# A change to a kernel

A Trainium2 kernel in raw Bass. Each change is traced through the code before it is run; then its result is given, and at the end why.

## The inputs

From the reference program:

~~~python
kernel_name = 'mk_gnn_preln_d1_gnn_r8_49c34e'
_drawn_inputs = setup_inputs
def setup_inputs(seed: int=0):
    np.random.seed(seed)
    _w = jnp.asarray
    def _rec_inputs():
        import jax
        import jax.numpy as jnp
        _gk = jax.random.key(seed)
        x = -0.000202 + 1 * jax.random.normal(jax.random.fold_in(_gk, 1), (12500, 128), jnp.float32)
        _s = jax.random.randint(jax.random.fold_in(_gk, 2), (200000,), 0, 12500, jnp.int32)
        _d = jax.random.randint(jax.random.fold_in(_gk, 3), (200000,), 0, 12500, jnp.int32)
        _loop = jnp.arange(12500, dtype=jnp.int32)
        src = jnp.concatenate([_s, _d, _loop])
        dst = jnp.concatenate([_d, _s, _loop])
        _o = jnp.argsort(dst, stable=True)
        src = src[_o]
        dst = dst[_o]
        edge_attr_64 = 0.000155561 + 1.00019 * jax.random.normal(jax.random.fold_in(_gk, 11), (412500, 64), jnp.float32)
        return (x, src, dst, edge_attr_64)
    x, src, dst, edge_attr_64 = _rec_inputs()
    def _L0_gnn_setup():
        import jax, jax.numpy as jnp
        import numpy as np
        N_NODES, N_EDGES = (6250, 75000)
        NODE_DIM, EDGE_DIM = (128, 64)
        H, HD = (4, 32)
        key = jax.random.key(seed)
        k = jax.random.split(key, 6)
        node_features = jax.random.normal(k[0], (N_NODES, NODE_DIM), jnp.float32)
        edge_indices = jax.random.randint(k[1], (2, N_EDGES), 0, N_NODES, jnp.int32)
        edge_features = jax.random.normal(k[2], (N_EDGES, EDGE_DIM), jnp.float32)
        W_node = jax.random.normal(k[3], (H * HD, NODE_DIM), jnp.float32) / np.sqrt(NODE_DIM).astype(np.float32)
        W_edge = jax.random.normal(k[4], (H * HD, EDGE_DIM), jnp.float32) / np.sqrt(EDGE_DIM).astype(np.float32)
        a = jax.random.normal(k[5], (H, 3 * HD), jnp.float32)
        return {'node_features': node_features, 'edge_indices': edge_indices, 'edge_features': edge_features, 'W_node': W_node, 'W_edge': W_edge, 'a': a}
    _L0_gnn_all = _L0_gnn_setup()
    _L0_gnn_in = {k: v for k, v in _L0_gnn_all.items() if k in ('W_node', 'W_edge', 'a')}
    del _L0_gnn_all
    return {'x': x, 'src': src, 'dst': dst, 'edge_attr_64': edge_attr_64, 'L0_gnn_W_node': _L0_gnn_in['W_node'], 'L0_gnn_W_edge': _L0_gnn_in['W_edge'], 'L0_gnn_a': _L0_gnn_in['a']}
def setup_inputs(seed=0):
    import zlib
    import numpy as np
    out = dict(_drawn_inputs(seed))
    spreads = {}
    factors = {}
    for name, (base, spread) in spreads.items():
        noise = np.random.default_rng([zlib.crc32(name.encode()), seed]).standard_normal(out[name].shape)
        drawn = base * np.exp(spread * noise) if base else spread * noise
        out[name] = jnp.asarray(drawn.astype(out[name].dtype))
    for name, factor in factors.items():
        out[name] = (out[name] * factor).astype(out[name].dtype)
    return out
~~~

## The kernel

This version passes the check below. Parts that the changes do not touch are left out, as marked.

~~~python
import concourse.bass as bass
from concourse import mybir
from contextlib import ExitStack
P = 128
N = 12500
E = 412500
D = 128
H = 4
HD = 32
K = 64
W = 98
NP = P * W
T = 3224
KB = 13
BLOCKS = T // KB
PAIRS2 = BLOCKS // 2
SLOTS = 4
HB = HD + 1
VAL = H * HB
ROW = VAL + H
COL = KB + 1
CL = 512
CE = P * T // CL
SENTINEL = 16000
BIG = 2.0 ** 126
EPS = 1e-5
NG = 7
STEPS = W // NG
UN = 8
ITERS = BLOCKS // UN
RING = 8
PIECES = 8
PT = T // PIECES
COUNTS = (0, 2, 4, 7, 12, 20, 29, 38, 47, 56, 65, 74, 83, 92, 99)
Q = 32
GW = P + Q
def graph_attention_kernel(nc, x, x_t, src, dstf, dst16, lasts, ends, first, ea, w_node, w_node_t, a_blk, we2,
                           ident_c, centre_c, cols_c, out):
    fp32, bf16, i32, i16 = mybir.dt.float32, mybir.dt.bfloat16, mybir.dt.int32, mybir.dt.int16
    ALU = mybir.AluOpType
    ACT = mybir.ActivationFunctionType
    ds = bass.ds
    rows = nc.dram_tensor("rows_scratch", [NP, ROW], fp32).ap()
    tnode_d = nc.dram_tensor("tnode_scratch", [NP, H], fp32).ap()
    rest_d = nc.dram_tensor("rest_scratch", [NP, 1], fp32).ap()
    tdst_d = nc.dram_tensor("tdst_scratch", [P * T + NP, H], fp32).ap()
    state_d = nc.dram_tensor("state_scratch", [P * T + 1, ROW], fp32).ap()
    ctx = ExitStack()
    with ctx:
        def sb(name, shape, dt):
            return ctx.enter_context(nc.sbuf_tensor(name, shape, dt))
        def ps(name, cols):
            return ctx.enter_context(nc.psum_tensor(name, [P, cols], fp32))
        def sem(name):
            return ctx.enter_context(nc.semaphore(name))
        big = sb("big", [P, T * H], fp32)
        td = big[:, :].rearrange("p (t h) -> p t h", h=H)
        hT = big[:, 0:NP]
        xr = big[:, 0:NP].rearrange("p (w d) -> p w d", d=D)
        idx = sb("idx", [P, 2, SLOTS * KB], i32)
        slots = sb("slots", [P, SLOTS * KB, ROW], fp32)
        V = sb("V", [P, 2, ROW * COL], fp32)
        R = sb("R", [P, 2, KB, ROW], fp32)
        eab = sb("eab", [P, 2, KB * P], fp32)
        pen = sb("pen", [P, BLOCKS, H, COL], bf16)
        pen_a = sb("pen_a", [P, T], bf16)
        att = sb("att", [P, H * COL], fp32)
        z = sb("z", [P, H * KB], fp32)
        z2 = sb("z2", [P, H * KB], fp32)
        dm = sb("dm", [P, H * KB], fp32)
        D1 = sb("D1", [P, 2, H * KB], fp32)
        D2 = sb("D2", [P, 2, H * COL], fp32)
        w_att = sb("w_att", [P, 4 * GW], fp32)
        ae_t = sb("ae_t", [P, KB * Q], fp32)
# ... lines 75 to 109 left out
        assert UN % (2 * SLOTS) == 0 and BLOCKS % UN == 0 and T % PIECES == 0
# ... lines 111 to 122 left out
        A = ps("A", 2048)
        ps_ae = [ps("ae0", 512), ps("ae1", 512)]
        ps_w = ps("wexp", 512)
        ps_x = ps("extra", 512)
        a_all = A[:, 0:VAL * COL]
        w_exp = [ps_w[:, 0:H * KB], ps_x[:, 0:H * KB]]
        var_p = [ps_x[:, 0:W // 2], ps_w[:, 0:W // 2]]
        centred = [A[:, k * 1024:k * 1024 + NG * P] for k in range(2)]
        WE = D + 2 * H
# ... lines 132 to 147 left out
        idx_dma = [sem(f"idx_dma{k}") for k in range(2)]
        ea_dma = [sem(f"ea_dma{k}") for k in range(2)]
        gather_dma = [sem(f"gather_dma{k}") for k in range(SLOTS)]
        store_dma = [sem(f"store_dma{k}") for k in range(2)]
        ae_done, ae_taken, d_ready, w_ready, a_ready, val_done, scanned, copied = (
            sem("ae_done"), sem("ae_taken"), sem("d_ready"), sem("w_ready"), sem("a_ready"), sem("val_done"),
            sem("scanned"), sem("copied"))
# ... lines 155 to 161 left out
        block = ctx.enter_context(nc.Block())
        def after(eng, s, v):
            if not (isinstance(v, int) and v <= 0):
                eng.wait_ge(s, v)
        def loop(eng, body):
            for q in range(UN):
                body(0, q)
            with eng.Fori(1, ITERS) as it:
                for q in range(UN):
                    body(it, q)
        EB = ITERS * UN
        hk = lambda a: a.rearrange("p (h t) -> p h t", h=H)
        vcols = lambda k: V[:, k, :].rearrange("p (c t) -> p c t", t=COL)
        mcols = lambda k: V[:, k, VAL * COL:ROW * COL]
        def tail_views():
            f = {}
            o = 0
            def take(n, parts=P):
                nonlocal o
                a = v_tail[0:parts, o:o + n]
                o += n
                return a
            f["pk"], f["pm"] = take(VAL), take(VAL)
            f["pw"], f["mk"] = take(P), take(P)
            f["mf"], f["e1"], f["e2"], f["sf"] = take(P + 1), take(P), take(P), take(P + 1)
            f["nm"] = take(P)
            assert o <= ROW * COL
            r0 = R[:, 0, :, :].rearrange("p a b -> p (a b)")
            q = 0
            def more(n, parts=P):
                nonlocal q
                a = r0[0:parts, q:q + n]
                q += n
                return a
            f["mf4"], f["g1"], f["g2"], f["sf4"] = more(P + 1, H), more(P, H), more(P, H), more(P + 1, H)
            f["cf"] = more(ROW)
            f["fx"] = more(3 * H)
            f["em"] = [more(NG * H).rearrange("p (w h) -> p w h", h=H) for _ in range(2)]
            f["tmp"] = more(VAL)
            f["den"] = more(H)
            f["dg"] = more(NG * H)
            assert q <= KB * ROW
            return f
        @block.sync
        def _(sp):
# ... lines 207 to 211 left out
            for g in range(STEPS):
                sp.dma_start(hT[:, g * NG * P:(g + 1) * NG * P], x_t[:, g * NG * P:(g + 1) * NG * P]).then_inc(loaded_x[g], 16)
            sp.dma_start(dst_s, dstf).then_inc(loaded_dst, 16)
            sp.dma_start(ends_s[:, :], ends).then_inc(loaded_ends, 16)
            sp.dma_start(first_i[:, :], first).then_inc(loaded_ends, 16)
# ... lines 217 to 219 left out
            sp.dma_start(idx[:, 0, :], src[:, 0:SLOTS * KB]).then_inc(idx_dma[0], 16)
# ... lines 221 to 224 left out
            for g in range(STEPS):
                sp.wait_ge(rows_ready, g + 1)
                sp.dma_start(rows.rearrange("(p w) r -> p w r", p=P)[:, g * NG:(g + 1) * NG, :], row_t[g % 2]).then_inc(rows_stored[g % 2], 16)
                if g == 6:
                    sp.wait_ge(tdst_filled, 64)
# ... lines 230 to 239 left out
            def store(b, k):
                sp.wait_ge(copied, b + 1)
                sp.dma_start(state_rows[:, ds(b * (KB * ROW), KB * ROW)], R[:, k, :, :].rearrange("p t r -> p (t r)")).then_inc(store_dma[k], 16)
            def body(it, q):
                i = it * UN + q
                if q % SLOTS == 0:
                    j = it * 2 + q // SLOTS
                    after(sp, gather_dma[SLOTS - 1], j * (16 * KB))
                    sp.dma_start(idx[:, 1 - q // SLOTS, :], src[:, ds(j * (SLOTS * KB) + SLOTS * KB, SLOTS * KB)]).then_inc(idx_dma[1 - q // SLOTS], 16)
                if q % 2 == 0:
                    d = it * (UN // 2) + q // 2
                    sp.wait_ge(ae_done, d + 1)
                    sp.dma_start(eab[:, q // 2 % 2, :], ea[ds(d * P + 2 * P, P), :]).then_inc(ea_dma[q // 2 % 2], 16)
                store(i, q % 2)
            loop(sp, body)
            sp.wait_ge(d_ready, EB)
            for k in range(2):
                sp.wait_ge(store_dma[k], 16 * (BLOCKS // 2))
# ... lines 258 to 267 left out
        def _(pool):
            def gather(buf, table, index, done):
                pool.indirect_dma_start(buf, None, table, bass.IndirectOffsetOnAxis(ap=index, axis=0)).then_inc(done, 16)
            def scatter(table, index, buf, done):
                pool.indirect_dma_start(table, bass.IndirectOffsetOnAxis(ap=index, axis=0), buf, None).then_inc(done, 16)
# ... lines 273 to 283 left out
            for g in range(STEPS):
                pool.wait_ge(put_ready, 1 if g < STEPS - 1 else 2)
                pool.wait_ge(rows_ready, g + 1)
                for n in range(NG):
                    k = g * NG + n
                    scatter(tdst_d[:, :], put_i[:, k:k + 1], tnode[:, k, :], scattered)
            pool.wait_ge(loaded_ends, 32)
            pool.wait_ge(tnode_stored, 16)
            gather(t_first[:, :], tnode_d[:, :], first_i[:, 0:1], first_dma)
            for k in range(2):
                pool.wait_ge(rows_stored[k], 16 * (STEPS // 2))
            def body(it, q):
                s = q % SLOTS
                if s == 0:
                    pool.wait_ge(idx_dma[q // SLOTS], it * 16 + 16)
                after(pool, val_done, it * UN + q - SLOTS + 1)
                pool.sem_inc(slots_taken, 1)
                for j in range(KB):
                    gather(slots[:, s * KB + j, :], rows[:, :], idx[:, q // SLOTS, s * KB + j:s * KB + j + 1], gather_dma[s])
            loop(pool, body)
            pool.wait_ge(rest_stored, 16)
            gather(x_first[:, :], x[:, :], first_i[:, 0:1], first_dma)
            gather(rest_first[:, :], rest_d[:, :], first_i[:, 0:1], first_dma)
            pool.wait_ge(flags_done, 1)
            pool.wait_ge(zero_stored, 16)
            for k in range(2):
                pool.wait_ge(store_dma[k], 16 * (BLOCKS // 2))
            pool.wait_ge(val_done, BLOCKS)
            gather(s_first[:, :], state_d[:, :], fe_i[:, 0:1], fix_gather)
            for g in range(STEPS):
                if g >= 7:
                    pool.wait_ge(group_done, g - 6)
                for n in range(NG):
                    k = g * NG + n
# ... lines 318 to 322 left out
        def _(act):
            act.wait_ge(half_done, 1)
            act.wait_ge(loaded_lasts, 32)
            def count_chunks(m):
                a, b = COUNTS[m], COUNTS[m + 1]
                for k in range(a, b):
                    nc.scalar.activation(junk_a[k % 9], last_b[:, :], ACT.Sign, bias=half_n[:, k:k + 1], scale=-1.0, accum_out=sgn[:, k:k + 1])
                act.drain()
                nc.scalar.activation(chunk_i[:, a:b], sgn[:, a:b], ACT.Copy, bias=CL / 2.0, scale=0.5).then_inc(chunk_ready, 1)
            def copy_weights():
                act.wait_ge(w_done, 1)
                act.wait_ge(consts, 1)
                nc.scalar.copy(w_ext[:, D:D + 2 * H], ps_x[:, 128:128 + 2 * H])
                for j in range(2):
                    last = nc.scalar.copy(w_att[j * K:(j + 1) * K, :].rearrange("p (a c) -> p a c", c=GW)[:, :, j * H:(j + 1) * H],
                                          ps_x[j * K:(j + 1) * K, 256:256 + H].rearrange("p (a c) -> p a c", a=1).broadcast_to([K, 4, H]))
                last.then_inc(w_copied, 1)
            def node_step(g):
                act.wait_ge(centre_done, g + 1)
                after(act, var_done, g - 1)
                nc.scalar.activation(sq[g % 2], centred[g % 2], ACT.Square)
                nc.scalar.activation(hT[:, g * NG * P:(g + 1) * NG * P], centred[g % 2], ACT.Relu).then_inc(squared, 1)
            def deviation(part):
                a, b = part * W // 2, (part + 1) * W // 2
                act.wait_ge(var_copied, part + 1)
                nc.scalar.activation(std[:, a:b], var_s[:, a:b], ACT.Sqrt).then_inc(std_done, 1)
# ... lines 349 to 356 left out
            deviation(1)
            act.wait_ge(pen_a_done, 1)
            act.wait_ge(pen_set, 1)
            for h in range(H):
                last = nc.scalar.activation(pen[:, :, h, 1:COL], pen_a[:, :].rearrange("p (b t) -> p b t", t=KB), ACT.Relu)
            last.then_inc(pen_done, 1)
            def body(it, q):
                i = it * UN + q
                v = q % 2
                act.wait_ge(d_ready, i + 1)
                after(act, val_done, i - 1)
                nc.scalar.activation(w_exp[v], D1[:, v, :], ACT.Exp).then_inc(w_ready, 1)
                after(act, scanned, i)
                nc.scalar.activation(a_all.rearrange("p (h v t) -> p h v t", h=H, v=HB),
                                     D2[:, v, :].rearrange("p (h a t) -> p h a t", h=H, a=1).broadcast_to([P, H, HB, COL]),
                                     ACT.Exp).then_inc(a_ready, 1)
            loop(act, body)
            act.wait_ge(mf_done, 1)
            f = tail_views()
            nc.scalar.activation(f["e1"], f["e1"], ACT.Exp)
            nc.scalar.activation(f["e2"], f["e2"], ACT.Exp)
            nc.scalar.activation(f["g1"], f["g1"], ACT.Exp)
            nc.scalar.activation(f["g2"], f["g2"], ACT.Exp).then_inc(fac_done, 1)
            act.wait_ge(fix_max, 1)
            nc.scalar.activation(f["fx"], f["fx"], ACT.Exp).then_inc(fix_exp, 1)
            for g in range(STEPS):
                act.wait_ge(get_dma[g], 16 * NG)
                after(act, group_done, g - 1)
                k = g * NG % 49
                nc.scalar.activation(f["em"][g % 2], slots[:, k:k + NG, VAL:ROW], ACT.Exp, scale=-1.0).then_inc(em_done, 1)
        @block.vector
        def _(dve):
# ... lines 389 to 393 left out
            nc.vector.memset(att[:, :], 0.0)
# ... lines 395 to 399 left out
            def count_within(k):
                dve.wait_ge(chunk_dma[k % RING], 16 * (k // RING + 1))
                nc.vector.tensor_scalar(junk_v[k % RING], ring[:, k % RING, :], cols[:, k:k + 1], None, ALU.is_lt, ALU.add,
                                        accum_out=within[:, k:k + 1]).then_inc(chunk_used, 1)
            def variance(part):
                a, b = part * W // 2, (part + 1) * W // 2
                dve.wait_ge(var_done, 7 * (part + 1))
                nc.vector.tensor_scalar(var_s[:, a:b], var_p[part], 1.0 / D, EPS, ALU.mult, ALU.add).then_inc(var_copied, 1)
# ... lines 408 to 434 left out
            def inverse_deviation():
                dve.wait_ge(std_done, 2)
                nc.vector.reciprocal(rstd[:, :], std[:, :])
                dve.drain()
                nc.vector.tensor_tensor(std[:, :], rstd[:, :], rstd[:, :], ALU.mult)
                dve.drain()
                nc.vector.tensor_tensor(std[:, :], std[:, :], var_s[:, :], ALU.mult)
                dve.drain()
                nc.vector.tensor_scalar(std[:, :], std[:, :], -0.5, 1.5, ALU.mult, ALU.add)
                dve.drain()
                nc.vector.tensor_tensor(rstd[:, :], rstd[:, :], std[:, :], ALU.mult)
                dve.drain()
            EARLY = W - NG
# ... lines 448 to 470 left out
            positions(EARLY, W, EARLY + 1)
            nc.vector.tensor_scalar(rest[:, :], deg[:, :], -1.0, float(E), ALU.mult, ALU.add).then_inc(rest_ready, 1)
            for g in range(1, STEPS):
                project_copy(g)
# ... lines 475 to 479 left out
            nc.vector.memset(pen[:, :, :, 0:1], -BIG).then_inc(pen_set, 1)
# ... lines 481 to 498 left out
            def targets(k):
                dve.wait_ge(td_dma[k], 16)
                a, b = k * PT, (k + 1) * PT
                if k == 0:
                    dve.wait_ge(first_dma, 16)
                    nc.vector.tensor_copy(td[:, 0, :], t_first[:, :])
                    dve.drain()
                for h in range(H):
                    nc.vector.tensor_tensor_scan(td[:, a:b, h], pen_a[:, a:b], td[:, a:b, h],
                                                 td[:, a - 1, h:h + 1] if k else -BIG, ALU.min, ALU.max)
            def logits(it, q):
                i = it * UN + q
                v = q % 2
                s = q % SLOTS
                if v == 0:
                    dve.wait_ge(ae_done, it * (UN // 2) + q // 2 + 1)
                    nc.vector.transpose(ae_t[:, :], ps_ae[q // 2 % 2][:, 0:KB * Q]).then_inc(ae_taken, 1)
                dve.wait_ge(gather_dma[s], it * (32 * KB) + 16 * KB * (q // SLOTS + 1))
                nc.vector.tensor_tensor(hk(z[:, :]), slots[:, s * KB:(s + 1) * KB, VAL:ROW].rearrange("p t h -> p h t"),
                                        td[:, ds(i * KB, KB), :].rearrange("p t h -> p h t"), ALU.add)
                dve.drain()
                nc.vector.tensor_tensor(hk(z2[:, :]), hk(z[:, :]),
                                        ae_t[:, :].rearrange("p (t c) -> p c t", c=Q)[:, v * H:(v + 1) * H, :], ALU.add)
                dve.drain()
                nc.vector.scalar_tensor_tensor(hk(att[:, :])[:, :, 1:COL], hk(z2[:, :]), 0.2, hk(z2[:, :]), ALU.mult, ALU.max)
                dve.drain()
                nc.vector.tensor_tensor_scan(mcols(v), pen[:, ds(i, 1), :, :].rearrange("p a h t -> p (a h t)"), att[:, :], 0.0, ALU.min, ALU.max)
                dve.drain()
                after(dve, a_ready, i - 1)
                nc.vector.tensor_tensor(hk(D1[:, v, :]), hk(att[:, :])[:, :, 1:COL], hk(mcols(v))[:, :, 1:COL], ALU.subtract)
                nc.vector.tensor_tensor(hk(dm[:, :]), hk(mcols(v))[:, :, 0:KB], hk(mcols(v))[:, :, 1:COL], ALU.subtract)
                nc.vector.tensor_copy(hk(att[:, :])[:, :, 0:1], hk(mcols(v))[:, :, KB:COL])
                dve.drain()
                nc.vector.scalar_tensor_tensor(hk(D2[:, v, :])[:, :, 1:COL], pen[:, ds(i, 1), :, 1:COL].rearrange("p a h t -> p (a h) t"),
                                               -BIG, hk(dm[:, :]), ALU.add, ALU.add)
                dve.drain().then_inc(d_ready, 1)
            def sums(b, k, s, fresh):
                dve.wait_ge(w_ready, b + 1)
                v4 = vcols(k)[:, 0:VAL, :].rearrange("p (h v) t -> p h v t", h=H)
                nc.vector.tensor_tensor(v4[:, :, :, 1:COL],
                                        slots[:, s * KB:(s + 1) * KB, 0:VAL].rearrange("p t (h v) -> p h v t", h=H),
                                        w_exp[k].rearrange("p (h a t) -> p h a t", h=H, a=1).broadcast_to([P, H, HB, KB]),
                                        ALU.mult).then_inc(val_done, 1)
                if fresh:
                    nc.vector.memset(vcols(k)[:, 0:VAL, 0:1], 0.0)
                else:
                    nc.vector.tensor_copy(vcols(k)[:, 0:VAL, 0:1], vcols(1 - k)[:, 0:VAL, KB:COL])
                dve.drain()
                dve.wait_ge(a_ready, b + 1)
                nc.vector.tensor_tensor_scan(V[:, k, 0:VAL * COL], a_all, V[:, k, 0:VAL * COL], 0.0, ALU.mult, ALU.add).then_inc(scanned, 1)
# ... lines 549 to 551 left out
            def body(it, q):
                logits(it, q)
                sums(it * UN + q, q % 2, q % SLOTS, isinstance(it, int) and q == 0)
                dve.drain()
                after(dve, store_dma[q % 2], it * (8 * UN) + 16 * (q // 2))
                nc.vector.tensor_copy(R[:, q % 2, :, :], vcols(q % 2)[:, :, 1:COL].rearrange("p c t -> p t c")).then_inc(copied, 1)
                if isinstance(it, int) and q < PIECES - 1:
                    targets(q + 1)
# ... lines 560 to 562 left out
            endc = vcols(1)[:, :, KB:COL].rearrange("p c a -> p (c a)")
            hv = lambda a: a.rearrange("p (h v) -> p h v", h=H)
            wide = lambda a, n: a.rearrange("p (h b) -> p h b", b=1).broadcast_to([P, H, n])
            nc.vector.tensor_copy(hv(f["pk"][:, 0:D]), hv(endc[:, 0:VAL])[:, :, 0:HD])
            nc.vector.tensor_copy(f["pk"][:, D:VAL].rearrange("p (h b) -> p h b", b=1), hv(endc[:, 0:VAL])[:, :, HD:HB])
            nc.vector.tensor_copy(hv(f["pm"][:, 0:D]), wide(endc[:, VAL:ROW], HD))
            nc.vector.tensor_copy(f["pm"][:, D:VAL], endc[:, VAL:ROW])
            nc.vector.tensor_copy(f["pw"], flag[:, 3:4].broadcast_to([P, P]))
            dve.wait_ge(store_dma[0], 16 * (BLOCKS // 2))
# ... lines 572 to 650 left out
        def _(pe):
# ... lines 652 to 656 left out
            def centring(g):
                pe.wait_ge(loaded_x[g], 16)
                after(pe, squared, g - 1)
                for a, b in ((0, 512), (512, NG * P)):
                    last = mm(centred[g % 2][:, a:b], centre[:, :], hT[:, g * NG * P + a:g * NG * P + b], start=True, stop=True)
                last.then_inc(centre_done, 1)
# ... lines 663 to 672 left out
            for g in range(STEPS):
                after(pe, rows_ready, g)
                for a, b, bank in proj:
                    for n in range(a, b):
                        last = mm(bank[:, (n - a) * WE:(n - a + 1) * WE], hT[:, (g * NG + n) * P:(g * NG + n + 1) * P], w_ext[:, :],
                                  start=True, stop=True)
                last.then_inc(projected, 1)
            pe.wait_ge(rows_ready, STEPS)
            def body(it, q):
                if q % 2 == 0:
                    k = q // 2 % 2
                    pe.wait_ge(ea_dma[k], it * 32 + 16 * (q // 4 + 1))
                    after(pe, ae_taken, it * (UN // 2) + q // 2 - 1)
                    for a in range(4):
                        last = mm(ps_ae[k][:, 0:KB * Q], w_att[:, a * P:(a + 1) * P], eab[:, k, a * KB * Q:(a + 1) * KB * Q],
                                  start=a == 0, stop=a == 3)
                    last.then_inc(ae_done, 1)
            loop(pe, body)
            f = tail_views()
            pe.wait_ge(end_packed, 1)
            tp(ps_ae[0][:, 0:P], f["pk"][:, 0:D], ident[:, :])
            tp(ps_ae[0][:, P:2 * P], f["pm"][:, 0:D], ident[:, :])
# ... lines 695 to 701 left out
def kernel(**inputs):
# ... lines 703 to 707 left out
    src = _np.asarray(inputs["src"])
    dst = _np.asarray(inputs["dst"])
    ea = _np.asarray(inputs["edge_attr_64"])
    w_node = _np.asarray(inputs["L0_gnn_W_node"])
    w_edge = _np.asarray(inputs["L0_gnn_W_edge"])
    att = _np.asarray(inputs["L0_gnn_a"])
    f4 = _np.float32
    xp = _np.zeros((NP, D), f4)
    xp[:N] = x
    xt = xp.reshape(P, W, D).transpose(2, 1, 0).reshape(D, NP)
    srcp = _np.zeros(P * T, _np.int32)
# ... lines 719 to 721 left out
    dst2 = dstp.reshape(P, T)
    dst512 = dstp.reshape(CL, CE)
# ... lines 724 to 728 left out
    eap = _np.zeros((P * T, K), f4)
    eap[:E] = ea
    eat = eap.reshape(4, Q, PAIRS2, 2, KB, K).transpose(2, 3, 5, 0, 4, 1).reshape(PAIRS2 * P, KB * P)
    eat = _np.concatenate([eat, _np.zeros((2 * P, KB * P), f4)])
# ... lines 733 to 740 left out
    given = {
        "x": xp, "x_t": xt, "src": _np.concatenate([srcp.reshape(P, T), _np.zeros((P, SLOTS * KB), _np.int32)], axis=1), "dstf": dst2.astype(f4), "dst16": dst512.astype(_np.int16),
# ... lines 743 to 748 left out
    for name, a in given.items():
        a = _np.ascontiguousarray(a)
        arrays[f"in_{name}_dram"] = a
        args.append(nc.dram_tensor(f"in_{name}_dram", a.shape, _mybir.dt.from_np(a.dtype), kind="ExternalInput").ap())
    args.append(nc.dram_tensor("out_0_dram", (NP + P, D), _mybir.dt.float32, kind="ExternalOutput").ap())
# ... lines 754 to 757 left out
~~~

## The check

Each version is built for the chip and then run in the instruction-level simulator with its race detector on. The run must end, and the outputs must be finite and agree with the reference within bounds. A version can fail by a data race, a semaphore race, a deadlock, NaN or inf, wrong values, a read of memory that it has not written, or a refusal by the build. The simulator fills memory that was never written with NaN and refuses most reads of bytes that still belong to an earlier tile.

## Change 1, to the kernel above

~~~diff
--- before.py
+++ after.py
@@ -13,8 +13,9 @@
 T = 3224
 KB = 13
 BLOCKS = T // KB
-PAIRS2 = BLOCKS // 2
-SLOTS = 4
+PAIRS = BLOCKS // 2
+PB = 2 * KB
+PCOL = PB + 1
 HB = HD + 1
 VAL = H * HB
 ROW = VAL + H
@@ -26,8 +27,8 @@
 EPS = 1e-5
 NG = 7
 STEPS = W // NG
-UN = 8
-ITERS = BLOCKS // UN
+UP = 4
+ITERS = PAIRS // UP
 RING = 8
 PIECES = 8
 PT = T // PIECES
@@ -57,19 +58,23 @@
         td = big[:, :].rearrange("p (t h) -> p t h", h=H)
         hT = big[:, 0:NP]
         xr = big[:, 0:NP].rearrange("p (w d) -> p w d", d=D)
-        idx = sb("idx", [P, 2, SLOTS * KB], i32)
-        slots = sb("slots", [P, SLOTS * KB, ROW], fp32)
-        V = sb("V", [P, 2, ROW * COL], fp32)
-        R = sb("R", [P, 2, KB, ROW], fp32)
+        idx = sb("idx", [P, 2, 2 * PB], i32)
+        slots = sb("slots", [P, 2 * PB, ROW], fp32)
+        V = sb("V", [P, 2, VAL * COL], fp32)
+        R = sb("R", [P, 2, PB, ROW], fp32)
         eab = sb("eab", [P, 2, KB * P], fp32)
-        pen = sb("pen", [P, BLOCKS, H, COL], bf16)
+        pen = sb("pen", [P, PAIRS, H, PCOL], bf16)
+        pen_end = sb("pen_end", [P, 2, H, COL], bf16)
         pen_a = sb("pen_a", [P, T], bf16)
-        att = sb("att", [P, H * COL], fp32)
-        z = sb("z", [P, H * KB], fp32)
-        z2 = sb("z2", [P, H * KB], fp32)
-        dm = sb("dm", [P, H * KB], fp32)
-        D1 = sb("D1", [P, 2, H * KB], fp32)
-        D2 = sb("D2", [P, 2, H * COL], fp32)
+        att = sb("att", [P, H * PCOL], fp32)
+        att_end = sb("att_end", [P, H * COL], fp32)
+        M = sb("M", [P, 2, H * PCOL], fp32)
+        z = sb("z", [P, H * PB], fp32)
+        z2 = sb("z2", [P, H * PB], fp32)
+        dm = sb("dm", [P, H * PB], fp32)
+        D1 = sb("D1", [P, 2, H * PB], fp32)
+        D2 = sb("D2", [P, 2, H * 2 * COL], fp32)
+        D2_end = sb("D2_end", [P, 2, H * COL], fp32)
         w_att = sb("w_att", [P, 4 * GW], fp32)
         ae_t = sb("ae_t", [P, KB * Q], fp32)
         w_ext = sb("w_ext", [P, D + 2 * H], fp32)
@@ -107,7 +112,7 @@
         flag = sb("flag", [P, 8], fp32)
         fe_i = sb("fe_i", [P, 1], i32)
         fix_i = sb("fix_i", [P, 1], i32)
-        assert UN % (2 * SLOTS) == 0 and BLOCKS % UN == 0 and T % PIECES == 0
+        assert UP % 4 == 0 and PAIRS % UP == 0 and T % PIECES == 0
         slot_flat = slots[:, :, :].rearrange("p a b -> p (a b)")
         sq = [slot_flat[:, k * NG * P:(k + 1) * NG * P] for k in range(2)]
         row_t = [slot_flat[:, 2 * NG * P + k * NG * ROW:2 * NG * P + (k + 1) * NG * ROW].rearrange("p (w r) -> p w r", r=ROW)
@@ -125,7 +130,7 @@
         ps_w = ps("wexp", 512)
         ps_x = ps("extra", 512)
         a_all = A[:, 0:VAL * COL]
-        w_exp = [ps_w[:, 0:H * KB], ps_x[:, 0:H * KB]]
+        w_exp = [ps_w[:, 0:H * PB], ps_x[:, 0:H * PB]]
         var_p = [ps_x[:, 0:W // 2], ps_w[:, 0:W // 2]]
         centred = [A[:, k * 1024:k * 1024 + NG * P] for k in range(2)]
         WE = D + 2 * H
@@ -147,7 +152,8 @@
         td_dma = [sem(f"td_dma{k}") for k in range(PIECES)]
         idx_dma = [sem(f"idx_dma{k}") for k in range(2)]
         ea_dma = [sem(f"ea_dma{k}") for k in range(2)]
-        gather_dma = [sem(f"gather_dma{k}") for k in range(SLOTS)]
+        gather_dma = [sem(f"gather_dma{k}") for k in range(2)]
+        gather_end = [sem(f"gather_end{k}") for k in range(2)]
         store_dma = [sem(f"store_dma{k}") for k in range(2)]
         ae_done, ae_taken, d_ready, w_ready, a_ready, val_done, scanned, copied = (
             sem("ae_done"), sem("ae_taken"), sem("d_ready"), sem("w_ready"), sem("a_ready"), sem("val_done"),
@@ -164,15 +170,18 @@
             if not (isinstance(v, int) and v <= 0):
                 eng.wait_ge(s, v)
         def loop(eng, body):
-            for q in range(UN):
+            for q in range(UP):
                 body(0, q)
-            with eng.Fori(1, ITERS) as it:
-                for q in range(UN):
+            with eng.Fori(1, ITERS - 1) as it:
+                for q in range(UP):
                     body(it, q)
-        EB = ITERS * UN
+            for q in range(UP):
+                body(ITERS - 1, q)
+        def at_end(it, q):
+            return isinstance(it, int) and it == ITERS - 1 and q == UP - 1
+        STORES = [16 * (PAIRS // 2), 16 * (PAIRS // 2 + 1)]
         hk = lambda a: a.rearrange("p (h t) -> p h t", h=H)
         vcols = lambda k: V[:, k, :].rearrange("p (c t) -> p c t", t=COL)
-        mcols = lambda k: V[:, k, VAL * COL:ROW * COL]
         def tail_views():
             f = {}
             o = 0
@@ -185,7 +194,7 @@
             f["pw"], f["mk"] = take(P), take(P)
             f["mf"], f["e1"], f["e2"], f["sf"] = take(P + 1), take(P), take(P), take(P + 1)
             f["nm"] = take(P)
-            assert o <= ROW * COL
+            assert o <= VAL * COL
             r0 = R[:, 0, :, :].rearrange("p a b -> p (a b)")
             q = 0
             def more(n, parts=P):
@@ -217,7 +226,7 @@
             sp.wait_ge(zeroed, 1)
             sp.dma_start(state_d[P * T:P * T + 1, :], zero_row[:, :]).then_inc(zero_stored, 16)
             td_rows = tdst_d[0:P * T, :].rearrange("(p t) h -> p (t h)", p=P)
-            sp.dma_start(idx[:, 0, :], src[:, 0:SLOTS * KB]).then_inc(idx_dma[0], 16)
+            sp.dma_start(idx[:, 0, :], src[:, 0:2 * PB]).then_inc(idx_dma[0], 16)
             sp.wait_ge(filled, 1)
             for k in range(H):
                 sp.wait_ge(centre_done, 8 + k)
@@ -237,24 +246,26 @@
                 a, b = k * PT * H, (k + 1) * PT * H
                 sp.dma_start(big[:, a:b], td_rows[:, a:b]).then_inc(td_dma[k], 16)
             state_rows = state_d[0:P * T, :].rearrange("(p t) r -> p (t r)", p=P)
-            def store(b, k):
-                sp.wait_ge(copied, b + 1)
-                sp.dma_start(state_rows[:, ds(b * (KB * ROW), KB * ROW)], R[:, k, :, :].rearrange("p t r -> p (t r)")).then_inc(store_dma[k], 16)
             def body(it, q):
-                i = it * UN + q
-                if q % SLOTS == 0:
-                    j = it * 2 + q // SLOTS
-                    after(sp, gather_dma[SLOTS - 1], j * (16 * KB))
-                    sp.dma_start(idx[:, 1 - q // SLOTS, :], src[:, ds(j * (SLOTS * KB) + SLOTS * KB, SLOTS * KB)]).then_inc(idx_dma[1 - q // SLOTS], 16)
+                p = it * UP + q
                 if q % 2 == 0:
-                    d = it * (UN // 2) + q // 2
-                    sp.wait_ge(ae_done, d + 1)
-                    sp.dma_start(eab[:, q // 2 % 2, :], ea[ds(d * P + 2 * P, P), :]).then_inc(ea_dma[q // 2 % 2], 16)
-                store(i, q % 2)
+                    j = it * 2 + q // 2
+                    after(sp, gather_dma[1], j * (16 * PB))
+                    sp.dma_start(idx[:, 1 - q // 2, :], src[:, ds(j * (2 * PB) + 2 * PB, 2 * PB)]).then_inc(idx_dma[1 - q // 2], 16)
+                sp.wait_ge(ae_done, p + 1)
+                sp.dma_start(eab[:, q % 2, :], ea[ds(p * P + 2 * P, P), :]).then_inc(ea_dma[q % 2], 16)
+                if at_end(it, q):
+                    for v in range(2):
+                        sp.wait_ge(copied, p + 1 + v)
+                        a, b = (p * 2 + v) * (KB * ROW), (p * 2 + v + 1) * (KB * ROW)
+                        sp.dma_start(state_rows[:, a:b], R[:, 1, v * KB:(v + 1) * KB, :].rearrange("p t r -> p (t r)")).then_inc(store_dma[1], 16)
+                else:
+                    sp.wait_ge(copied, p + 1)
+                    sp.dma_start(state_rows[:, ds(p * (PB * ROW), PB * ROW)], R[:, q % 2, :, :].rearrange("p t r -> p (t r)")).then_inc(store_dma[q % 2], 16)
             loop(sp, body)
-            sp.wait_ge(d_ready, EB)
+            sp.wait_ge(d_ready, PAIRS + 1)
             for k in range(2):
-                sp.wait_ge(store_dma[k], 16 * (BLOCKS // 2))
+                sp.wait_ge(store_dma[k], STORES[k])
             for m in range(STEPS // 2):
                 a, b = m * 2 * NG, (m + 1) * 2 * NG
                 sp.dma_start(xr[:, a:b, :], x.rearrange("(p w) d -> p w d", p=P)[:, a:b, :]).then_inc(x_again[m], 16)
@@ -293,13 +304,13 @@
             for k in range(2):
                 pool.wait_ge(rows_stored[k], 16 * (STEPS // 2))
             def body(it, q):
-                s = q % SLOTS
-                if s == 0:
-                    pool.wait_ge(idx_dma[q // SLOTS], it * 16 + 16)
-                after(pool, val_done, it * UN + q - SLOTS + 1)
+                if q % 2 == 0:
+                    pool.wait_ge(idx_dma[q // 2], it * 16 + 16)
+                after(pool, val_done, it * (2 * UP) + 2 * q - 2)
                 pool.sem_inc(slots_taken, 1)
-                for j in range(KB):
-                    gather(slots[:, s * KB + j, :], rows[:, :], idx[:, q // SLOTS, s * KB + j:s * KB + j + 1], gather_dma[s])
+                for j in range(PB):
+                    k = q % 2 * PB + j
+                    gather(slots[:, k, :], rows[:, :], idx[:, q // 2, k:k + 1], gather_end[j // KB] if at_end(it, q) else gather_dma[q % 2])
             loop(pool, body)
             pool.wait_ge(rest_stored, 16)
             gather(x_first[:, :], x[:, :], first_i[:, 0:1], first_dma)
@@ -307,7 +318,7 @@
             pool.wait_ge(flags_done, 1)
             pool.wait_ge(zero_stored, 16)
             for k in range(2):
-                pool.wait_ge(store_dma[k], 16 * (BLOCKS // 2))
+                pool.wait_ge(store_dma[k], STORES[k])
             pool.wait_ge(val_done, BLOCKS)
             gather(s_first[:, :], state_d[:, :], fe_i[:, 0:1], fix_gather)
             for g in range(STEPS):
@@ -358,18 +369,39 @@
             act.wait_ge(pen_a_done, 1)
             act.wait_ge(pen_set, 1)
             for h in range(H):
-                last = nc.scalar.activation(pen[:, :, h, 1:COL], pen_a[:, :].rearrange("p (b t) -> p b t", t=KB), ACT.Relu)
+                nc.scalar.activation(pen_end[:, :, h, 1:COL], pen_a[:, T - PB:T].rearrange("p (b t) -> p b t", t=KB), ACT.Relu)
+                last = nc.scalar.activation(pen[:, :, h, 1:PCOL], pen_a[:, :].rearrange("p (b t) -> p b t", t=PB), ACT.Relu)
             last.then_inc(pen_done, 1)
+            def decay(d2):
+                nc.scalar.activation(a_all.rearrange("p (h v t) -> p h v t", h=H, v=HB),
+                                     d2.rearrange("p h (a t) -> p h a t", a=1).broadcast_to([P, H, HB, COL]), ACT.Exp).then_inc(a_ready, 1)
+            def copy_sums(k, v):
+                return nc.scalar.copy(R[:, k, v * KB:(v + 1) * KB, 0:VAL], vcols(v)[:, :, 1:COL].rearrange("p c t -> p t c"))
             def body(it, q):
-                i = it * UN + q
-                v = q % 2
-                act.wait_ge(d_ready, i + 1)
-                after(act, val_done, i - 1)
-                nc.scalar.activation(w_exp[v], D1[:, v, :], ACT.Exp).then_inc(w_ready, 1)
-                after(act, scanned, i)
-                nc.scalar.activation(a_all.rearrange("p (h v t) -> p h v t", h=H, v=HB),
-                                     D2[:, v, :].rearrange("p (h a t) -> p h a t", h=H, a=1).broadcast_to([P, H, HB, COL]),
-                                     ACT.Exp).then_inc(a_ready, 1)
+                p = it * UP + q
+                k = q % 2
+                if at_end(it, q):
+                    for v in range(2):
+                        act.wait_ge(d_ready, p + 1 + v)
+                        nc.scalar.activation(w_exp[1 - v][:, 0:H * KB], D1[:, 1 - v, 0:H * KB], ACT.Exp).then_inc(w_ready, 1)
+                        decay(hk(D2_end[:, v, :]))
+                        if v == 0:
+                            act.wait_ge(store_dma[1], 16 * (p // 2))
+                        nc.scalar.copy(R[:, 1, v * KB:(v + 1) * KB, VAL:ROW], hk(M[:, 1 - v, 0:H * COL])[:, :, 1:COL].rearrange("p h t -> p t h"))
+                        act.wait_ge(scanned, 2 * p + 1 + v)
+                        copy_sums(1, v).then_inc(copied, 1)
+                    return
+                act.wait_ge(d_ready, p + 1)
+                nc.scalar.activation(w_exp[k], D1[:, k, :], ACT.Exp).then_inc(w_ready, 1)
+                d2 = D2[:, k, :].rearrange("p (h v t) -> p h v t", h=H, v=2)
+                decay(d2[:, :, 0, :])
+                act.wait_ge(scanned, it * (2 * UP) + 2 * q + 1)
+                decay(d2[:, :, 1, :])
+                after(act, store_dma[k], it * (8 * UP) + 16 * (q // 2))
+                nc.scalar.copy(R[:, k, :, VAL:ROW], hk(M[:, k, :])[:, :, 1:PCOL].rearrange("p h t -> p t h"))
+                copy_sums(k, 0)
+                act.wait_ge(scanned, it * (2 * UP) + 2 * q + 2)
+                copy_sums(k, 1).then_inc(copied, 1)
             loop(act, body)
             act.wait_ge(mf_done, 1)
             f = tail_views()
@@ -391,6 +423,7 @@
             nc.vector.memset(ones[:, :], 1.0)
             nc.vector.memset(w_att[:, :], 0.0)
             nc.vector.memset(D2[:, :, :], -BIG)
+            nc.vector.memset(D2_end[:, :, :], -BIG)
             nc.vector.memset(att[:, :], 0.0)
             for k in range(2):
                 nc.vector.memset(row_t[k], 1.0)
@@ -477,6 +510,7 @@
             nc.vector.tensor_tensor(pick[:, :], pick[:, :], none_f[:, :], ALU.mult)
             dve.drain()
             nc.vector.scalar_tensor_tensor(get_i[:, :], cnt[:, 1:W + 1], -1.0, pick[:, :], ALU.add, ALU.add)
+            nc.vector.memset(pen_end[:, :, :, 0:1], -BIG)
             nc.vector.memset(pen[:, :, :, 0:1], -BIG).then_inc(pen_set, 1)
             dve.wait_ge(loaded_ends, 32)
             nc.vector.tensor_scalar(junk_w, dst_s, ends_s[:, 1:2], None, ALU.is_equal, ALU.add, accum_out=flag[:, 4:5])
@@ -506,69 +540,83 @@
                 for h in range(H):
                     nc.vector.tensor_tensor_scan(td[:, a:b, h], pen_a[:, a:b], td[:, a:b, h],
                                                  td[:, a - 1, h:h + 1] if k else -BIG, ALU.min, ALU.max)
-            def logits(it, q):
-                i = it * UN + q
-                v = q % 2
-                s = q % SLOTS
-                if v == 0:
-                    dve.wait_ge(ae_done, it * (UN // 2) + q // 2 + 1)
-                    nc.vector.transpose(ae_t[:, :], ps_ae[q // 2 % 2][:, 0:KB * Q]).then_inc(ae_taken, 1)
-                dve.wait_ge(gather_dma[s], it * (32 * KB) + 16 * KB * (q // SLOTS + 1))
-                nc.vector.tensor_tensor(hk(z[:, :]), slots[:, s * KB:(s + 1) * KB, VAL:ROW].rearrange("p t h -> p h t"),
-                                        td[:, ds(i * KB, KB), :].rearrange("p t h -> p h t"), ALU.add)
-                dve.drain()
-                nc.vector.tensor_tensor(hk(z2[:, :]), hk(z[:, :]),
-                                        ae_t[:, :].rearrange("p (t c) -> p c t", c=Q)[:, v * H:(v + 1) * H, :], ALU.add)
-                dve.drain()
-                nc.vector.scalar_tensor_tensor(hk(att[:, :])[:, :, 1:COL], hk(z2[:, :]), 0.2, hk(z2[:, :]), ALU.mult, ALU.max)
-                dve.drain()
-                nc.vector.tensor_tensor_scan(mcols(v), pen[:, ds(i, 1), :, :].rearrange("p a h t -> p (a h t)"), att[:, :], 0.0, ALU.min, ALU.max)
-                dve.drain()
-                after(dve, a_ready, i - 1)
-                nc.vector.tensor_tensor(hk(D1[:, v, :]), hk(att[:, :])[:, :, 1:COL], hk(mcols(v))[:, :, 1:COL], ALU.subtract)
-                nc.vector.tensor_tensor(hk(dm[:, :]), hk(mcols(v))[:, :, 0:KB], hk(mcols(v))[:, :, 1:COL], ALU.subtract)
-                nc.vector.tensor_copy(hk(att[:, :])[:, :, 0:1], hk(mcols(v))[:, :, KB:COL])
-                dve.drain()
-                nc.vector.scalar_tensor_tensor(hk(D2[:, v, :])[:, :, 1:COL], pen[:, ds(i, 1), :, 1:COL].rearrange("p a h t -> p (a h) t"),
-                                               -BIG, hk(dm[:, :]), ALU.add, ALU.add)
+            def logits(p, k, u, v, n, a, a_next, pen_u, d2):
+                h1 = lambda t, c: t[:, 0:H * c].rearrange("p (h t) -> p h t", h=H)
+                zv, z2v, m, av = h1(z, n), h1(z2, n), h1(M[:, u, :], n + 1), h1(a, n + 1)
+                nc.vector.tensor_tensor(zv, slots[:, k * PB + v * KB:k * PB + v * KB + n, VAL:ROW].rearrange("p t h -> p h t"),
+                                        td[:, ds(p * PB + v * KB, n), :].rearrange("p t h -> p h t"), ALU.add)
+                dve.drain()
+                ae = ae_t[:, :].rearrange("p (t c) -> p c t", c=Q)[:, v * H:v * H + n // KB * H, :].rearrange("p (b h) t -> p b h t", h=H)
+                halves = lambda t: t[:, 0:H * n].rearrange("p (h b t) -> p b h t", h=H, t=KB)
+                nc.vector.tensor_tensor(halves(z2), halves(z), ae, ALU.add)
+                dve.drain()
+                nc.vector.scalar_tensor_tensor(av[:, :, 1:n + 1], z2v, 0.2, z2v, ALU.mult, ALU.max)
+                dve.drain()
+                nc.vector.tensor_tensor_scan(M[:, u, 0:H * (n + 1)], pen_u.rearrange("p a h t -> p (a h t)"), a[:, 0:H * (n + 1)], 0.0, ALU.min, ALU.max)
+                dve.drain()
+                nc.vector.tensor_tensor(h1(D1[:, u, :], n), av[:, :, 1:n + 1], m[:, :, 1:n + 1], ALU.subtract)
+                nc.vector.tensor_tensor(h1(dm, n), m[:, :, 0:n], m[:, :, 1:n + 1], ALU.subtract)
+                nc.vector.tensor_copy(hk(a_next)[:, :, 0:1], m[:, :, n:n + 1])
+                dve.drain()
+                nc.vector.scalar_tensor_tensor(d2.rearrange("p (h b t) -> p h b t", h=H, t=COL)[:, :, :, 1:COL],
+                                               pen_u.rearrange("p a h t -> p (a h) t")[:, :, 1:n + 1].rearrange("p h (b t) -> p h b t", t=KB),
+                                               -BIG, h1(dm, n).rearrange("p h (b t) -> p h b t", t=KB), ALU.add, ALU.add)
                 dve.drain().then_inc(d_ready, 1)
-            def sums(b, k, s, fresh):
-                dve.wait_ge(w_ready, b + 1)
-                v4 = vcols(k)[:, 0:VAL, :].rearrange("p (h v) t -> p h v t", h=H)
-                nc.vector.tensor_tensor(v4[:, :, :, 1:COL],
-                                        slots[:, s * KB:(s + 1) * KB, 0:VAL].rearrange("p t (h v) -> p h v t", h=H),
-                                        w_exp[k].rearrange("p (h a t) -> p h a t", h=H, a=1).broadcast_to([P, H, HB, KB]),
-                                        ALU.mult).then_inc(val_done, 1)
+            def sums(k, v, w4, ready, fresh):
+                v4 = vcols(v).rearrange("p (h v) t -> p h v t", h=H)
+                a = k * PB + v * KB
+                nc.vector.tensor_tensor(v4[:, :, :, 1:COL], slots[:, a:a + KB, 0:VAL].rearrange("p t (h v) -> p h v t", h=H),
+                                        w4.rearrange("p h (a t) -> p h a t", a=1).broadcast_to([P, H, HB, KB]), ALU.mult).then_inc(val_done, 1)
                 if fresh:
-                    nc.vector.memset(vcols(k)[:, 0:VAL, 0:1], 0.0)
+                    nc.vector.memset(vcols(v)[:, :, 0:1], 0.0)
                 else:
-                    nc.vector.tensor_copy(vcols(k)[:, 0:VAL, 0:1], vcols(1 - k)[:, 0:VAL, KB:COL])
-                dve.drain()
-                dve.wait_ge(a_ready, b + 1)
-                nc.vector.tensor_tensor_scan(V[:, k, 0:VAL * COL], a_all, V[:, k, 0:VAL * COL], 0.0, ALU.mult, ALU.add).then_inc(scanned, 1)
+                    if v:
+                        dve.drain()
+                    nc.vector.tensor_copy(vcols(v)[:, :, 0:1], vcols(1 - v)[:, :, KB:COL])
+                dve.drain()
+                dve.wait_ge(a_ready, ready)
+                nc.vector.tensor_tensor_scan(V[:, v, :], a_all, V[:, v, :], 0.0, ALU.mult, ALU.add).then_inc(scanned, 1)
             dve.wait_ge(pen_done, 1)
             targets(0)
             dve.drain()
             def body(it, q):
-                logits(it, q)
-                sums(it * UN + q, q % 2, q % SLOTS, isinstance(it, int) and q == 0)
-                dve.drain()
-                after(dve, store_dma[q % 2], it * (8 * UN) + 16 * (q // 2))
-                nc.vector.tensor_copy(R[:, q % 2, :, :], vcols(q % 2)[:, :, 1:COL].rearrange("p c t -> p t c")).then_inc(copied, 1)
-                if isinstance(it, int) and q < PIECES - 1:
-                    targets(q + 1)
+                p = it * UP + q
+                k = q % 2
+                dve.wait_ge(ae_done, p + 1)
+                nc.vector.transpose(ae_t[:, :], ps_ae[k][:, 0:KB * Q]).then_inc(ae_taken, 1)
+                if at_end(it, q):
+                    for v in range(2):
+                        dve.wait_ge(gather_end[v], 16 * KB)
+                        logits(p, k, 1 - v, v, KB, att_end, att_end, pen_end[:, v:v + 1, :, :], D2_end[:, v, :])
+                        dve.wait_ge(w_ready, p + 1 + v)
+                        if v == 0:
+                            dve.wait_ge(copied, p)
+                        sums(k, v, hk(w_exp[1 - v][:, 0:H * KB]), 2 * p + 1 + v, False)
+                    return
+                dve.wait_ge(gather_dma[k], it * (16 * PB * UP // 2) + 16 * PB * (q // 2 + 1))
+                logits(p, k, k, 0, PB, att, att_end if isinstance(it, int) and it == ITERS - 1 and q == UP - 2 else att, pen[:, ds(p, 1), :, :], D2[:, k, :])
+                dve.wait_ge(w_ready, p + 1)
+                after(dve, copied, p)
+                for v in range(2):
+                    sums(k, v, hk(w_exp[k])[:, :, v * KB:(v + 1) * KB], it * (2 * UP) + 2 * q + 1 + v, isinstance(p, int) and p == 0 and v == 0)
+                if isinstance(p, int) and p < UP:
+                    for m in range(2 * q + 1, min(2 * q + 3, PIECES)):
+                        targets(m)
+                        dve.drain()
             loop(dve, body)
             dve.drain()
             f = tail_views()
-            endc = vcols(1)[:, :, KB:COL].rearrange("p c a -> p (c a)")
+            end_v = vcols(1)[:, :, KB:COL].rearrange("p c a -> p (c a)")
+            end_m = hk(M[:, 0, 0:H * COL])[:, :, KB:COL].rearrange("p h a -> p (h a)")
             hv = lambda a: a.rearrange("p (h v) -> p h v", h=H)
             wide = lambda a, n: a.rearrange("p (h b) -> p h b", b=1).broadcast_to([P, H, n])
-            nc.vector.tensor_copy(hv(f["pk"][:, 0:D]), hv(endc[:, 0:VAL])[:, :, 0:HD])
-            nc.vector.tensor_copy(f["pk"][:, D:VAL].rearrange("p (h b) -> p h b", b=1), hv(endc[:, 0:VAL])[:, :, HD:HB])
-            nc.vector.tensor_copy(hv(f["pm"][:, 0:D]), wide(endc[:, VAL:ROW], HD))
-            nc.vector.tensor_copy(f["pm"][:, D:VAL], endc[:, VAL:ROW])
+            dve.wait_ge(copied, PAIRS)
+            nc.vector.tensor_copy(hv(f["pk"][:, 0:D]), hv(end_v)[:, :, 0:HD])
+            nc.vector.tensor_copy(f["pk"][:, D:VAL].rearrange("p (h b) -> p h b", b=1), hv(end_v)[:, :, HD:HB])
+            nc.vector.tensor_copy(hv(f["pm"][:, 0:D]), wide(end_m, HD))
+            nc.vector.tensor_copy(f["pm"][:, D:VAL], end_m)
             nc.vector.tensor_copy(f["pw"], flag[:, 3:4].broadcast_to([P, P]))
-            dve.wait_ge(store_dma[0], 16 * (BLOCKS // 2))
+            dve.wait_ge(store_dma[0], STORES[0])
             nc.vector.memset(f["mf"], 0.0)
             nc.vector.memset(f["mf4"], 0.0)
             nc.vector.memset(f["sf"], 0.0)
@@ -679,14 +727,14 @@
                 last.then_inc(projected, 1)
             pe.wait_ge(rows_ready, STEPS)
             def body(it, q):
-                if q % 2 == 0:
-                    k = q // 2 % 2
-                    pe.wait_ge(ea_dma[k], it * 32 + 16 * (q // 4 + 1))
-                    after(pe, ae_taken, it * (UN // 2) + q // 2 - 1)
-                    for a in range(4):
-                        last = mm(ps_ae[k][:, 0:KB * Q], w_att[:, a * P:(a + 1) * P], eab[:, k, a * KB * Q:(a + 1) * KB * Q],
-                                  start=a == 0, stop=a == 3)
-                    last.then_inc(ae_done, 1)
+                k = q % 2
+                p = it * UP + q
+                pe.wait_ge(ea_dma[k], it * (8 * UP) + 16 * (q // 2 + 1))
+                after(pe, ae_taken, p - 1)
+                for a in range(4):
+                    last = mm(ps_ae[k][:, 0:KB * Q], w_att[:, a * P:(a + 1) * P], eab[:, k, a * KB * Q:(a + 1) * KB * Q],
+                              start=a == 0, stop=a == 3)
+                last.then_inc(ae_done, 1)
             loop(pe, body)
             f = tail_views()
             pe.wait_ge(end_packed, 1)
@@ -728,7 +776,7 @@
     ends[:-1, 3] = dst2[1:, 0]
     eap = _np.zeros((P * T, K), f4)
     eap[:E] = ea
-    eat = eap.reshape(4, Q, PAIRS2, 2, KB, K).transpose(2, 3, 5, 0, 4, 1).reshape(PAIRS2 * P, KB * P)
+    eat = eap.reshape(4, Q, PAIRS, 2, KB, K).transpose(2, 3, 5, 0, 4, 1).reshape(PAIRS * P, KB * P)
     eat = _np.concatenate([eat, _np.zeros((2 * P, KB * P), f4)])
     a_blk = _np.zeros((P, 3 * H), f4)
     for h in range(H):
@@ -739,7 +787,7 @@
     cols[:, W + 1] = _np.arange(P) * T
     cols[:, W + 2] = NP + _np.arange(P)
     given = {
-        "x": xp, "x_t": xt, "src": _np.concatenate([srcp.reshape(P, T), _np.zeros((P, SLOTS * KB), _np.int32)], axis=1), "dstf": dst2.astype(f4), "dst16": dst512.astype(_np.int16),
+        "x": xp, "x_t": xt, "src": _np.concatenate([srcp.reshape(P, T), _np.zeros((P, 2 * PB), _np.int32)], axis=1), "dstf": dst2.astype(f4), "dst16": dst512.astype(_np.int16),
         "lasts": dst512[:, -1].astype(f4).reshape(1, CL), "ends": ends, "first": dst2[:, 0:1], "ea": eat,
         "w_node": w_node, "w_node_t": w_node.T, "a_blk": a_blk, "we2": _np.concatenate([w_edge, w_edge], axis=1),
         "ident": _np.eye(P, dtype=f4), "centre": (_np.eye(P) - 1.0 / P).astype(f4), "cols": cols,
~~~

### Trace

1. Hunks in diff order.
   - Constants: PAIRS = 124, PB = 26, PCOL = 27, UP = 4, ITERS = 31.
   - SBUF: V loses its M part. R doubles. pen goes by pair. M, pen_end, att_end and D2_end are new.
   - w_exp has 104 columns in ps_w and ps_x.
   - Semaphores: gather_dma[2], gather_end[2].
   - `loop` peels its last trip; `at_end` and `STORES` are new.
   - SP: idx, eab and store bodies. Pool: gathers by pair. ACT: pen_end, decays, and the copies into R that DVE used to do.
   - DVE: memsets, logits, sums, body, tail reads. PE: one product per pair. Host: renames and the src padding.

2. Loop trips. BLOCKS = 248 and PAIRS = 124. `loop` runs it = 0, then `Fori(1, 30)` gives 1..29, then it = 30 as an int. The last pair is p = 123, k = 1, and `at_end` holds only there. In the Fori, `isinstance(p, int)` is false, so `fresh` and `targets` stay in the static trips. For p = 120..122, `p < UP` excludes targets.

3. Space. R grows by 2·13·136·4 = 14144 bytes. V falls from 15232 to 14784, pen from 27776 to 26784. M adds 864, pen_end, att_end and D2_end about 900, and the widened small buffers about 1.7 KB. The printed tensors come to roughly 180 KB of the about 208 KiB usable. Other allocations are in left-out lines, so the total cannot be formed. In PSUM, 132·14 = 1848 of A's 2048 columns are used and 104 fit in one bank.

4. Index buffers. At even q, SP waits for gather_dma[1] at j·416, j = it·2 + q//2, then reloads buffer 1−q//2. Block j−1 holds pairs 2j−2 and 2j−1. The count covers the odd pair, but does it cover the even one? SP's preceding body already waited `copied` ≥ 2j, which needs both pairs consumed. At it = 30, q = 2: j = 61, and odd pairs through 121 give 61·416. The src slice is 3224..3276, exactly the padding. Pool's idx_dma waits are 16 at it = 0 and 32 at it = 1, matched by the initial load plus one load per trip.

5. Slots. Pool at pair p waits val_done 2p−2, the number completed after pair p−2, the last user of that half. DVE waits `it * 832 + 416 * (q // 2 + 1)`; for p = 2 (it 0, q 2) that is 832 on gather_dma[0], the second even pair. For p = 122 it is 30·832 + 832 = 25792 = 62·416. Pair 123 uses gather_end[0] and [1], 13 gathers each, waited at 16·13. A later pair's increments cannot fill an earlier wait, since its gathers need that pair's val_done.

6. Edge products. PE waits ea_dma[k] at it·32 + 16(q//2+1): pair 0 needs 16, pair 5 needs 48, and the initial load plus SP's loads give that. It waits ae_taken p−1, the transpose of pair p−2 in the same bank. SP's last load reads rows 125·128 to 126·128, within the two padded blocks.

7. Logits shapes. For n = 26, z is (h, 26). `halves` splits it as (h b t) and matches ae's (b h) rows 0:8. For n = 13, rows v·4..v·4+4. The scan runs over 108 or 56 elements, pen_u and att alike. D2 has 112 columns as h, b, 14; columns 0 hold −BIG from the memset, so each half restarts from V's carried column. The second half's first decay is m[13]−m[14], right for a state relative to m[13].

8. Is att_end fully written before its scan, since it has no memset? Pair 122 (it = 30, q = 2) passes `att_end` as a_next and writes columns 0. `scalar_tensor_tensor(av[:, :, 1:n + 1], ...)` writes the rest. pen_end has memset column 0 and the two-block Relu, ordered by pen_set and pen_done.

9. ACT and DVE over A. At pair p, ACT's first decay follows d_ready p+1, raised by a drain after scan 2p. The second follows scanned 2p+1. DVE's scans wait a_ready 2p+1 and 2p+2. So reads and writes of A's banks never overlap. w_exp[k] is rewritten only after d_ready, behind DVE's earlier sums; at the end, w_exp[1] then w_exp[0], again each after d_ready.

10. Does removing `after(dve, a_ready, i - 1)` expose D1, D2 or M? ACT reads D1[k], D2[k] and M[k] for pair p before copied p+1. DVE waits `after(dve, copied, p)` in pair p+1 with value p+1, ahead of logits(p+2). At the end, v = 0 writes M[1] and D1[1], last read in pair 121, closed by the wait in pair 122. v = 1 writes M[0] and D1[0]; `dve.wait_ge(copied, p)` at v = 0 means pairs through 122 are complete.

11. V across engines. DVE overwrites V[0] and V[1] in pair p after copied ≥ p, so ACT's copies of pair p−1 have finished. ACT copies V[0] after scanned 2p+1 and V[1] after 2p+2. While ACT reads V[0], DVE only reads it too, for the carry, and the drain for v = 1 precedes that read.

12. R and stores. ACT waits store_dma[k] at it·32 + 16(q//2) = 16·(p//2), the earlier stores of that parity; at the end 16·61 for pairs 1..121. The Copy of columns 132:136 and the first sums copy precede `copy_sums(k, 1).then_inc(copied, 1)` on ACT, whose queue the Trainium skill's PSUM page calls strict FIFO. SP stores after copied p+1. Totals are 62 stores for k = 0 and 61 + 2 for k = 1, equal to STORES. Both final stores share one semaphore, but every later wait asks for the full sum 1008, so no partial count is used.

13. Could there be a cycle? In pair p ACT gives w_ready and the first decay before waiting scanned 2p+1. DVE needs those and copied p, from the finished pair p−1. The second decay precedes ACT's wait for a store, which needs an older `copied`. SP's ae_done wait needs ae_taken p−1 only. At the end d_ready reaches 125 = PAIRS+1, w_ready 125, a_ready 248, val_done 248 and copied 125. All waits are reachable.

14. Targets. q = 0 does pieces 1, 2; q = 1 does 3, 4; q = 2 does 5, 6; q = 3 does 7. Pairs 0..3 read td up to column 104, inside piece 0 (403 columns). Each scan is drained before the next reads td[:, a−1].

15. Tail. v_tail takes 1162 columns of 1848. DVE waits copied ≥ 124, reached after ACT's final read of V[0], before writing `pk`. end_v reads V[1]; end_m reads M[0], where v = 1 wrote with u = 0. mf4 and its neighbours lie in R[:, 0], guarded by STORES[0]. The definition of v_tail is in left-out lines and is not guessed at.

16. No printed line yields a fault. The riskiest new access is ACT reading V and M while DVE moves on. It is closed by `after(dve, copied, p)` and, for the split last pair, `dve.wait_ge(copied, p)`. The remaining doubt is the SBUF total and unseen aliases. A pass is forecast.

Verdict before the run: it passes the check (chance of passing: 82 in 100).

### Result

The version passed the check. It also gave the right result on a Trainium2 chip.

## Why change 1 passed

A near version failed with a data race:

~~~text
RaceCondition: Single-core race (core 0)
READ(big) without proper synchronization with prior op WRITE(big) which is DVE instruction #297, but this READ is only synchronized with DVE instructions through #295.
Prior Instruction I-3262 : DVE TensorScalarPtr wait:S[td_dma1]>=16 out=[dt.float32@big_set+1612:[[12896, 128], [4, 403]]] in=[dt.bfloat16@pen_a_set+403:[[3224, 128], [1, 403]], dt.float32@big_set+1608:[[12896, 128], [1, 1]], dt.float32@big_set+1612:[[12896, 128], [4, 403]]] op0=AluOpType.min reverse0=False op1=AluOpType.max reverse1=False apply_transpose=False is_tensor_scalar_addr=False is_scalar_tensor_tensor=True is_tensor_tensor_scan=True negate_second_output=False 
[cut]
~~~

From that version to this one:

~~~diff
--- before.py
+++ after.py
@@ -542,5 +542,4 @@
                                                  td[:, a - 1, h:h + 1] if k else -BIG, ALU.min, ALU.max)
             def logits(p, k, u, v, n, a, a_next, pen_u, d2):
-                dve.drain()
                 h1 = lambda t, c: t[:, 0:H * c].rearrange("p (h t) -> p h t", h=H)
                 zv, z2v, m, av = h1(z, n), h1(z2, n), h1(M[:, u, :], n + 1), h1(a, n + 1)
@@ -604,4 +603,5 @@
                     for m in range(2 * q + 1, min(2 * q + 3, PIECES)):
                         targets(m)
+                        dve.drain()
             loop(dve, body)
             dve.drain()
~~~

The change runs two `targets` pieces back to back: `for m in range(2 * q + 1, min(2 * q + 3, PIECES))` calls pieces 1 and 2 at q = 0. Each later piece seeds its scans from `td[:, a - 1, h:h + 1]`, the last column its predecessor wrote. In the kernel before, one piece ran per body, and the drains in the next `logits` separated the pieces.

The near version had its drain at the head of `logits`, after both pieces, so nothing ordered piece 1 before piece 2.

Its message names the write: `wait:S[td_dma1]>=16`, output at 1612 = 403·4, so piece 1, h = 0, DVE #297. The read is cut. Likely it is piece 2's seed, column 805 at offset 3220, which that scan writes last. It was covered only through #295.

Here `dve.drain()` follows every `targets(m)`. It orders piece to piece, and the last piece before the next body's read of td, so the head drain is not needed.

The deciding rule is that a Vector instruction reading what an earlier one wrote needs explicit ordering. The message applies it, and the Trainium skill's VectorE page says the pipeline's own DRAIN does not make such a read safe.

The trace in hindsight. The forecast was right. Step 14 decided it: it lists pieces 1 and 2, 3 and 4, 5 and 6, then 7, and names the read of `td[:, a−1]`. Its words "Each scan is drained" are false. One drain follows each piece of four scans, and those four touch separate h columns. Step 13's "only" is too strong: PE's product also waits for ea_dma[k], which SP's own earlier loads raise, so there is still no cycle. Step 16 ranked the ACT reads of V and M above this place. The counts recomputed agree, among them 25792, 1162, 1008 and the slice 3224..3276. Step 6's initial eab loads, step 15's `v_tail` and the full SBUF total rested on left-out lines; the pass settles that the build found space and the race detector found no fault in them.

To carry over. When a change makes successive Vector scans run back to back, each seeded from the last column of the one before, check for an explicit drain or wait between them, not only before the next other consumer.
